# A change to a kernel

A Trainium2 kernel in raw Bass. Each change is traced through the code before it is run; then its result is given, and at the end why.

## The inputs

From the reference program:

~~~python
kernel_name = 'mk_audio_tower_d1_tok_audfeat768_r4_9b4633'
~~~

The reference program's inputs, by name, type and shape:

~~~text
x: float32 [32, 125, 192]
L0_attn_W_down: float32 [192, 192]
L0_attn_b_down: float32 [192]
L0_attn_Wq: float32 [192, 192]
L0_attn_Wk: float32 [192, 192]
L0_attn_Wv: float32 [192, 192]
L0_attn_Wo: float32 [192, 192]
L0_attn_W1: float32 [3, 64, 64]
L0_attn_b1: float32 [3, 1, 64]
L0_attn_ttt_g: float32 [3, 64]
L0_attn_ttt_b: float32 [3, 64]
L0_attn_lr_w: float32 [192, 3]
L0_attn_lr_b: float32 [3]
L0_attn_post_g: float32 [192]
L0_attn_post_b: float32 [192]
L0_attn_norm_g: float32 [192]
L0_attn_norm_b: float32 [192]
L0_attn_W_up: float32 [192, 192]
L0_attn_b_up: float32 [192]
L0_ffn_router_w: float32 [8, 192]
L0_ffn_probe_w: float32 [24, 192]
L0_ffn_router_emb: float32 [8, 24]
L0_ffn_fatigue: float32 [8]
L0_ffn_energy: float32 [8]
L0_ffn_w_fast1: float32 [8, 192, 768]
L0_ffn_w_slow1: float32 [8, 192, 768]
L0_ffn_h_fast1: float32 [8, 192, 768]
L0_ffn_m_gate1: float32 [8]
L0_ffn_b1: float32 [8, 768]
L0_ffn_w_fast2: float32 [8, 768, 192]
L0_ffn_w_slow2: float32 [8, 768, 192]
L0_ffn_h_fast2: float32 [8, 768, 192]
L0_ffn_m_gate2: float32 [8]
L0_ffn_b2: float32 [8, 192]
~~~

## The kernel

This version passes the check below. Parts that the changes do not touch are left out, as marked.

~~~python
from contextlib import ExitStack
import concourse.bass as bass
from concourse import mybir
from concourse.bass import IndirectOffsetOnAxis, ds
F32 = mybir.dt.float32
I32 = mybir.dt.int32
ALU = mybir.AluOpType
ACT = mybir.ActivationFunctionType
AX = mybir.AxisListType
def audio_tower_kernel(nc, io, out):
    B, T_IN, D = io["x"].shape
    SEG = 128
    S = SEG // 2
    H, HD = io["L0_attn_ttt_g"].shape
    E, _, HID = io["L0_ffn_w_fast1"].shape
    DR = io["L0_ffn_probe_w"].shape[0]
    P = 128
    NT = B * S // P
    R = B * H
    KB = D - P
    S_IN = (T_IN + 1) // 2
    BLK = 8
    NB = S // BLK
    G4 = 4
    NG = B * S // 512
    with ExitStack() as ctx:
        def sb(name, shape, dt=F32):
            return ctx.enter_context(nc.sbuf_tensor(name, shape, dt))
        def dram(name, shape, dt=F32):
            return nc.dram_tensor(name, shape, dt, kind="Internal").ap()
        sems = {}
        def sem(name):
            sems[name] = ctx.enter_context(nc.semaphore(name))
            return sems[name]
        arena = sb("arena", [P, 48128])
        at = 0
        def cut(n):
            nonlocal at
            at += n
            return arena[:, at - n:at]
        X = cut(NT * D)
        KQM = cut(R * 2 * S)
        GW = cut(R * HD)
        CC = cut(S * HD)
        MN = cut(S * 2 * BLK)
# ... lines 46 to 51 left out
        hTa = W2[:, 2 * NT * P:3 * NT * P]
        hTb = W2[0:KB + 1, 3 * NT * P:4 * NT * P]
        vk = W2[:, 0:NT * D].rearrange("p (i d) -> p i d", d=D)
        Wd = [GW[:, 0:D], GW[KB:P, D:2 * D]]
        Wkq = [GW[:, 384:768].rearrange("p (h c e) -> p h c e", h=H, c=2),
               GW[0:KB, 768:1152].rearrange("p (h c e) -> p h c e", h=H, c=2)]
        NQV = 2 * D + H
        Wqv = [GW[:, 1152:1152 + NQV], GW[0:KB + 1, 1152 + NQV:1152 + 2 * NQV]]
        qst = GW[:, 2048:2048 + 4 * D].rearrange("p (i d) -> p i d", d=D)
        xT_sb = [KQM[:, k * 2 * P:(k + 1) * 2 * P] for k in range(2)]
        Sm = [KQM[:, 512 + k * P:512 + (k + 1) * P] for k in range(2)]
        Ex = [KQM[:, 768 + k * P:768 + (k + 1) * P] for k in range(2)]
        ExT = [KQM[:, 1024 + k * P:1024 + (k + 1) * P] for k in range(2)]
        kqm = KQM.rearrange("p (r c t) -> p r c t", c=2, t=S)
        gw = GW.rearrange("p (r e) -> p r e", e=HD)
# ... lines 67 to 69 left out
        cc = CC[0:R, :].rearrange("p (t e) -> p t e", e=HD)
        PRS = sb("PRS", [P, 2 * 14 * HD])
        PR = [PRS[:, 14 * HD * k:14 * HD * (k + 1)].rearrange("p (n e) -> p n e", e=HD) for k in range(2)]
        Gst = sb("Gst", [R, 4, HD])
        U = sb("U", [R, 2, HD])
        JK = sb("JK", [R, HD])
        PG = sb("PG", [R, HD])
        PC = sb("PC", [R, HD])
        Wv_ = sb("Wv_", [R, HD])
        M2 = sb("M2", [R, 2, HD])
        MY = sb("MY", [R, 2, 2 * BLK])
        sc = sb("sc", [R, 8])
        usum = sb("usum", [R, 2])
        UC = sb("UC", [R, HD])
        y1 = sb("y1", [R, 2])
        eta96 = sb("eta96", [R, S])
# ... lines 86 to 88 left out
        ident = sb("ident", [P, P])
# ... lines 90 to 101 left out
        etal = sb("etal", [P, H, NT])
        etaT = CC[0:H * NT, NT * D:NT * D + P]
        w0h = sb("w0h", [HD, H, HD])
# ... lines 105 to 108 left out
        def tiles(region, at, n, w=D):
            return [region[:, at + w * k:at + w * (k + 1)] for k in range(n)]
        ZS = tiles(X, 0, 5)
        TN = tiles(X, 960, 2)
        XN = tiles(X, 1344, 3)
# ... lines 114 to 116 left out
        QR = tiles(MN, 512, 2)
# ... lines 118 to 120 left out
        SQ = PRS[:, 768:768 + D]
# ... lines 122 to 124 left out
        emb = sb("emb", [E, DR + 4])
        enT = sb("enT", [DR, E])
        rw = sb("rw", [E, D])
        pw = sb("pw", [DR, D])
        ones8 = sb("ones8", [E, P])
        dg8 = sb("dg8", [E, E])
        dgj = sb("dgj", [E, DR])
        Wr = sb("Wr", [P, 2, 2 * E + DR])
        NR = 2 * E + DR
        LG = CC[:, NT * D:NT * (D + NR)].rearrange("p (i n) -> p i n", n=NR)
# ... lines 135 to 139 left out
        KH = HID // P
# ... lines 141 to 143 left out
        TK = 2
        SLOTS = TK * B * S // P + E
        NI = NT * E
        ka = 0
        def kcut(n):
            nonlocal ka
            ka += n
            return KQM[:, ka - n:ka]
        def rv(n=E):
            return kcut(NT * n).rearrange("p (i e) -> p i e", e=n)
# ... lines 154 to 173 left out
        def gcut(n):
            nonlocal ga
            ga += n
            return GW[:, ga - n:ga]
# ... lines 178 to 185 left out
        XG = [gcut(2 * P) for k in range(4)]
        xgT = gcut(2 * P)
        RL = gcut(HID)
        HT2 = gcut(HID)
        YO = [gcut(D) for k in range(4)]
# ... lines 191 to 195 left out
        bank = [ctx.enter_context(nc.psum_tensor(f"bank{k}", [P, 512], F32)) for k in range(8)]
# ... lines 197 to 202 left out
        consts = sem("consts")
# ... lines 204 to 222 left out
        hmix_st = sem("hmix_st")
        xnT_done = sem("xnT_done")
        xnT_out = sem("xnT_out")
        hd_done = sem("hd_done")
# ... lines 227 to 229 left out
        k_out = sem("k_out")
        q_out = sem("q_out")
        qv_done = sem("qv_done")
        qt_out = sem("qt_out")
        vk_out = sem("vk_out")
        q_st = [sem(f"q_st{k}") for k in range(4)]
        eta_done = sem("eta_done")
        eta_out = sem("eta_out")
        gram_done = sem("gram_done")
        km_out = sem("km_out")
        qm_out = sem("qm_out")
# ... lines 241 to 243 left out
        w0_out = sem("w0_out")
        b0_out = sem("b0_out")
        gw_rep = sem("gw_rep")
        km_st = sem("km_st")
        mn_zero = sem("mn_zero")
        mn_in = sem("mn_in")
        mne_out = sem("mne_out")
        eta_in = sem("eta_in")
# ... lines 252 to 254 left out
        rt_prep = sem("rt_prep")
        rt_sq = sem("rt_sq")
        rt_mm = sem("rt_mm")
# ... lines 258 to 324 left out
        r_out = sem("r_out")
        my_out = sem("my_out")
        m2_out = sem("m2_out")
        pr_out = sem("pr_out")
        g_out = sem("g_out")
        g_in = [sem(f"g_in{k}") for k in range(4)]
        grp_done = sem("grp_done")
        far_done = sem("far_done")
        far_out = sem("far_out")
        a_in = [sem(f"a_in{t}") for t in range(BLK)]
        block = ctx.enter_context(nc.Block())
        SC = float(D) ** -0.5
        FAR0 = 9
        RD = {"nsq": 2, "cnt": 20, "d": 21, "B": 43}
        @block.gpsimd
        def _(eng):
            eng.memset(ident[:, :], 0.0).then_inc(consts, 1)
            eng.memset(maskbd[:, :], 0.0).then_inc(consts, 1)
            eng.memset(negc[:, :], -1.0).then_inc(consts, 1)
            eng.wait_ge(consts, 3)
            eng.affine_select(out=ident[:, :], in_=ident[:, :], compare_op=ALU.not_equal, fill=1.0,
                              base=0, pattern=[[-1, P]], channel_multiplier=1).then_inc(consts, 1)
            eng.wait_ge(consts, 4)
            eng.memset(maskbd[0:S, S:P], -1e30).then_inc(consts, 1)
            eng.memset(maskbd[S:P, 0:S], -1e30).then_inc(consts, 1)
            eng.wait_ge(consts, 6)
            eng.affine_select(out=negc[:, :], in_=negc[:, :], compare_op=ALU.is_ge, fill=0.0,
                              base=0, pattern=[[1, S]], channel_multiplier=-1).then_inc(consts, 1)
            eng.memset(MN, 0.0).then_inc(mn_zero, 1)
            eng.wait_ge(mn_zero, 1)
            eng.memset(W1B[KB:P, :], 0.0).then_inc(w1b_zero, 1)
            eng.wait_ge(w1b_zero, 1)
            na = 0
            for c in range(4):
                e2 = slice(2 * c, 2 * c + 2)
                eng.wait_ge(w_sc, 8 * (c + 1))
                for n in ("w_fast1", "h_fast1"):
                    w = io["L0_ffn_" + n]
                    eng.dma_start(w1a[:, e2, :], w[e2, 0:P, :].rearrange("e p n -> p e n"), accum_op=ALU.add).then_inc(w_acc, 16)
                    eng.dma_start(w1b[0:KB, e2, :], w[e2, P:D, :].rearrange("e p n -> p e n"), accum_op=ALU.add).then_inc(w_acc, 16)
                    na += 32
                    eng.wait_ge(w_acc, na)
# ... lines 367 to 375 left out
            def y_tile(i):
                k = i % 2
                eng.wait_ge(qr_in[k], 16 * (i // 2 + 1))
                eng.tensor_tensor(QR[k], QR[k], btok[:, :], ALU.add).then_inc(qb_out, 1)
                eng.wait_ge(zn_out, i + 1)
                eng.tensor_tensor(ZS[i % 5], ZS[i % 5], gtok[:, :], ALU.mult).then_inc(yg_out, 1)
                eng.wait_ge(yg_out, i + 1)
                eng.wait_ge(qb_out, i + 1)
                eng.tensor_tensor(ZS[i % 5], ZS[i % 5], QR[k], ALU.add).then_inc(y_out, 1)
# ... lines 385 to 405 left out
            def gather(s):
                if s >= 4:
                    eng.wait_ge(xgT_done, s - 3)
                eng.indirect_dma_start(out=XG[s % 4][:, 0:D], out_offset=None, in_=xn_d,
                                       in_offset=IndirectOffsetOnAxis(ap=idx[:, s:s + 1], axis=0)).then_inc(xg_in[s % 4], 16)
            def add(s):
                eng.wait_ge(yo_out, s + 1)
                if s >= 1:
                    eng.wait_ge(y_add, 16 * s)
                eng.indirect_dma_start(out=acc_d, out_offset=IndirectOffsetOnAxis(ap=idx[:, s:s + 1], axis=0), in_=YO[s % 4],
                                       in_offset=None, compute_op=ALU.add).then_inc(y_add, 16)
# ... lines 417 to 428 left out
        CONSTS = 7
        @block.sync
        def _(eng):
# ... lines 432 to 455 left out
            eng.dma_start(emb[:, 0:DR], io["L0_ffn_router_emb"]).then_inc(rt_in, 16)
            eng.dma_start(rw[:, :], io["L0_ffn_router_w"]).then_inc(rt_in, 16)
            eng.dma_start(pw[:, :], io["L0_ffn_probe_w"]).then_inc(rt_in, 16)
            for c, n in enumerate(("post_g", "post_b", "norm_g", "norm_b")):
                for k in range(2):
                    eng.dma_start(gcol[:, k, c:c + 1], io["L0_attn_" + n][KB * k:KB * k + P].rearrange("(k o) -> k o", o=1)).then_inc(rt_in, 16)
            for k in range(2):
                eng.dma_start(mg[:, k, :], io[f"L0_ffn_m_gate{k + 1}"].partition_broadcast(P)).then_inc(rt_in, 16)
            eng.dma_start(ebias[:, :], io["L0_ffn_energy"].partition_broadcast(P)).then_inc(rt_in, 16)
            eng.dma_start(fat[:, :], io["L0_ffn_fatigue"].partition_broadcast(P)).then_inc(rt_in, 16)
            eng.wait_ge(w1b_zero, 1)
            eng.dma_start(W1B[KB:KB + 1, :], io["L0_ffn_b1"].rearrange("e (o n) -> o (e n)", o=1)).then_inc(rt_in, 16)
            for c in range(4):
                e2 = slice(2 * c, 2 * c + 2)
                eng.dma_start(w1a[:, e2, :], io["L0_ffn_w_slow1"][e2, 0:P, :].rearrange("e p n -> p e n")).then_inc(w1_in, 16)
                eng.dma_start(w1b[0:KB, e2, :], io["L0_ffn_w_slow1"][e2, P:D, :].rearrange("e p n -> p e n")).then_inc(w1_in, 16)
            eng.wait_ge(h_out, NT)
            eng.dma_start(hmix_d.rearrange("(i p) d -> p i d", p=P), hmix).then_inc(hmix_st, 16)
            for i in range(NT):
                eng.wait_ge(qt_out, i + 1)
                eng.dma_start(q_d[i * P:(i + 1) * P, :], qst[:, i % 4, :]).then_inc(q_st[i % 4], 16)
            eng.wait_ge(hmix_st, 16)
            eng.wait_ge(eta_out, 1)
            eng.dma_start(eta96[:, :], etaT).then_inc(eta_in, 16)
            def spread(J):
                eng.wait_ge(far_out, 4 * (J + 1))
                if J >= 2:
                    eng.wait_ge(grp_done, BLK * (J - 1) + 6)
                for t in range(BLK):
                    eng.dma_start(ablk[J % 2][:, HD * t:HD * (t + 1)], far_sb[t:R:32, :]).then_inc(a_in[t], 16)
            for q in range(6):
                eng.wait_ge(km_out, 4 * (q + 1))
                eng.dma_start(km_d[:, 16 * q:16 * (q + 1), :], kqm[HD:P, 16 * q:16 * (q + 1), 0, :]).then_inc(km_st, 16)
                if 4 * q + 3 >= FAR0 > 4 * q - 1:
                    spread(0)
                if q == 2:
                    cdv = c_d.rearrange("(i p) d -> p i d", p=P)
                    for k in range(2):
# ... lines 494 to 500 left out
            eng.wait_ge(km_st, 16 * 6)
            eng.wait_ge(mn_zero, 1)
            for J in range(NB):
                n = min(2 * BLK, S - BLK * J)
                eng.dma_start(mn[:, BLK * J:BLK * (J + 1), 0:n],
                              km_d[BLK * J:BLK * (J + 1), :, BLK * J:BLK * J + n].rearrange("s r w -> r s w")).then_inc(mn_in, 16)
            for t in range(S):
                eng.wait_ge(g_out, t + 1)
                eng.dma_start(GW[HD + t:HD + t + 1, :], Gst[:, t % 4, :]).then_inc(g_in[t % 4], 16)
                J = t // BLK
                if t % BLK == 6 and J < NB - 1:
# ... lines 512 to 543 left out
        NW = 7 * 2 + 1 + 2
        @block.tensor
        def _(eng):
            eng.wait_ge(consts, CONSTS)
            def xT(i):
                eng.wait_ge(x_in[i // 4], 32)
                if i >= 2:
                    eng.wait_ge(xT_out, i - 1)
                eng.transpose(bank[i % 2][:, 0:P], xs[:, i, 0:P], ident[:, :])
                eng.transpose(bank[i % 2][:, P:2 * P], xs[:, i, KB:D], ident[:, :]).then_inc(xT_done, 1)
            def scores(i):
                eng.wait_ge(xT_out, i + 1)
                if i >= 2:
                    eng.wait_ge(mx_out, i - 1)
                ps = bank[2 + i % 2][:, 0:P]
                xa, xb = xT_sb[i % 2][:, 0:P], xT_sb[i % 2][KB:P, P:2 * P]
                eng.matmul(ps, xa, xa, start=True, stop=False)
                eng.matmul(ps, xb, xb, start=False, stop=True).then_inc(s_done, 1)
            def eT(i):
                eng.wait_ge(exp_out, i + 1)
                if i >= 2:
                    eng.wait_ge(eT_out, i - 1)
                eng.transpose(bank[4 + i % 2][:, 0:P], Ex[i % 2], ident[:, :]).then_inc(eT_done, 1)
            def mix(i):
                eng.wait_ge(eT_out, i + 1)
                if i >= 2:
                    eng.wait_ge(h_out, i - 1)
                eng.matmul(bank[6 + i % 2][:, 0:D], ExT[i % 2], xs[:, i, :], start=True, stop=True).then_inc(o_done, 1)
# ... lines 572 to 580 left out
            def xnT(i):
                eng.wait_ge(xn_out, i + 1)
                if i >= 2:
                    eng.wait_ge(xnT_out, i - 1)
                eng.transpose(bank[i % 2][:, 0:P], xs[:, i, 0:P], ident[:, :])
                eng.transpose(bank[i % 2][:, P:2 * P], xs[:, i, KB:D], ident[:, :]).then_inc(xnT_done, 1)
            def down(g):
                eng.wait_ge(xnT_out, 4 * (g + 1))
                if g == 0:
                    eng.wait_ge(w_in, 16 * NW)
                if g >= 1:
                    eng.wait_ge(hT_out, 2 * g)
                tiles = slice(4 * g, 4 * g + 4)
                for m, (a, b) in enumerate(((0, P), (P, D))):
                    ps = bank[2 + m][0:b - a, :]
                    eng.matmul(ps, Wd[0][:, a:b], xnTs[:, tiles, 0, :], start=True, stop=False)
                    eng.matmul(ps, Wd[1][:, a:b], xnTs[KB:P, tiles, 1, :], start=False, stop=True).then_inc(hd_done, 1)
            for i in range(NT):
                xnT(i)
                if i % 4 == 3:
                    down(i // 4)
            def kq(n):
                g, h = divmod(n, H)
                eng.wait_ge(hT_out, 2 * (g + 1))
                if n >= 2:
                    eng.wait_ge(k_out, n - 1)
                    eng.wait_ge(q_out, n - 1)
                cols = slice(512 * g, 512 * (g + 1))
                ps = bank[4 + n % 2]
                eng.matmul(ps[:, :], Wkq[0][:, h, :, :].rearrange("p c e -> p (c e)"), hTa[:, cols], start=True, stop=False)
                eng.matmul(ps[:, :], Wkq[1][:, h, :, :].rearrange("p c e -> p (c e)"), hTb[0:KB, cols], start=False, stop=True).then_inc(kq_done, 1)
            def qv(i):
                if i == 0:
                    eng.wait_ge(wprep, 4)
                if i >= 2:
                    eng.wait_ge(qt_out, i - 1)
                    eng.wait_ge(vk_out, i - 1)
                cols = slice(P * i, P * (i + 1))
                ps = bank[6 + i % 2][:, 0:NQV]
                eng.matmul(ps, hTa[:, cols], Wqv[0], start=True, stop=False)
                eng.matmul(ps, hTb[:, cols], Wqv[1], start=False, stop=True).then_inc(qv_done, 1)
            for g in range(NG):
                for h in range(H):
                    kq(H * g + h)
                for i in range(4 * g, 4 * g + 4):
                    qv(i)
            eng.wait_ge(vk_out, NT)
            eng.transpose(bank[0][0:H * NT, 0:P], etal[:, :, :].rearrange("p h i -> p (h i)"), ident[:, :]).then_inc(eta_done, 1)
            def grams(n):
                if n == 0:
                    eng.wait_ge(k_out, H * NG)
                    eng.wait_ge(q_out, H * NG)
                ps = bank[1 + n % 3]
                if n >= 3:
                    eng.wait_ge(qm_out, n - 2)
                for j in range(4):
                    mm = eng.matmul(ps[0:S, P * j:P * (j + 1)], kqm[0:HD, 4 * n + j, 0, :],
                                    kqm[0:HD, 4 * n + j, :, :].rearrange("p c t -> p (c t)"), start=True, stop=True)
                mm.then_inc(gram_done, 1)
            def far(J, part, span=16):
                K = HD + BLK * max(0, J - 1)
                for j in range(span * part, min(span * (part + 1), R)):
                    b, h = divmod(j, H)
                    row = 32 * h + b
                    if j % 24 == 0 and J >= 1:
                        eng.wait_ge(far_out, 4 * (J - 1) + j // 24 + 1)
                    mm = eng.matmul(bank[4 + b // 8][32 * h:32 * h + 32, HD * (b % 8):HD * (b % 8 + 1)],
                                    kqm[0:K, row, 0:2, :].rearrange("p c t -> p (c t)")[:, BLK * J:BLK * J + 32],
                                    gw[0:K, row, :], start=True, stop=True)
                    if j % 24 == 23:
                        mm.then_inc(far_done, 1)
            idr = ident[0:R, 0:R]
            def open_z(J):
                eng.matmul(bank[J % 2][0:R, :], idr, b0r[:, :].unsqueeze(1).broadcast_to([R, BLK, HD]),
                           start=True, stop=False, skip_group_check=True)
            eng.wait_ge(rt_prep, 5)
            eng.transpose(bank[6][0:DR, 0:E], emb[:, 0:DR], ident[0:E, 0:E]).then_inc(rt_mm, 1)
            for n in range(4):
                grams(n)
            eng.wait_ge(rt_prep, 6)
            for k in range(2):
                ch = slice(KB * k, KB * k + P)
                o = NR * k
                eng.matmul(bank[7][:, o:o + E], rw[:, ch], ident[0:E, 0:E], start=True, stop=False, skip_group_check=True)
                eng.matmul(bank[7][:, o:o + E], ones8[:, :], dg8[:, :], start=False, stop=True, skip_group_check=True)
                eng.matmul(bank[7][:, o + E:o + 2 * E], pw[:, ch], enT[:, :], start=True, stop=True, skip_group_check=True)
                eng.matmul(bank[7][:, o + 2 * E:o + NR], pw[:, ch], ident[0:DR, 0:DR], start=True, stop=True,
                           skip_group_check=True).then_inc(rt_mm, 1)
            for n in range(4, FAR0 + 1):
                grams(n)
            eng.wait_ge(gw_rep, 3)
            eng.wait_ge(rt_prep, 7)
            for part in range(6):
                far(0, part)
            for n in range(FAR0 + 1, R // 4):
                grams(n)
            eng.wait_ge(b0_out, 3)
            eng.wait_ge(eta_out, 1)
            open_z(0)
            for t in range(BLK):
                eng.wait_ge(a_in[t], 16)
            eng.matmul(bank[0][0:R, :], idr, ablk[0], start=False, stop=False, skip_group_check=True).then_inc(grp_done, 1)
            SPAN = 20
            for t in range(S - 2):
# ... lines 685 to 790 left out
            def x_T(s, k, g):
                eng.wait_ge(xg_in[k], 16 * (g + 1))
                eng.transpose(bank[4][:, 0:P], XG[k][:, 0:P], ident[:, :])
                eng.transpose(bank[4][:, P:2 * P], XG[k][:, P:2 * P], ident[:, :]).then_inc(xgT_done, 1)
            def layer1(s):
                e = eng.value_load(ex[0:1, ds(s, 1)], min_val=0, max_val=E - 1)
                eng.wait_ge(xgT_out, s + 1)
                for m in range(2):
                    ps = bank[m][:, 0:HID // 2]
                    o = HID // 2 * m
                    eng.matmul(ps, xgT[:, 0:P], W1A[:, ds(e * HID + o, HID // 2)], start=True, stop=False)
                    eng.matmul(ps, xgT[:, P:2 * P], W1B[:, ds(e * HID + o, HID // 2)], start=False, stop=True).then_inc(l1_done, 1)
            def layer2(s):
                e = eng.value_load(ex[0:1, ds(s, 1)], min_val=0, max_val=E - 1)
                if not (isinstance(s, int) and s == 0):
                    eng.wait_ge(yb_out, s)
                eng.wait_ge(hid_out, 2 * s + 2)
                for c in range(KH):
                    mm = eng.matmul(bank[7][:, 0:D], HT2[:, P * c:P * (c + 1)], W2[:, ds(e * (KH * D) + D * c, D)],
                                    start=c == 0, stop=c == KH - 1)
                mm.then_inc(l2_done, 1)
            def hid_T(s):
                eng.wait_ge(relu_out, 2 * s + 2)
                for c in range(KH):
                    mm = eng.transpose(bank[5 + c // 3][:, P * (c % 3):P * (c % 3 + 1)], RL[:, P * c:P * (c + 1)], ident[:, :])
                    if c % 3 == 2:
                        mm.then_inc(hid_done, 1)
            def slots(g, first, last):
                for k in range(4):
                    s = 4 * g + k
                    layer1(s)
                    if not (last and k == 3):
                        x_T(s + 1, (k + 1) % 4, g + (k + 1) // 4)
                    if not (first and k == 0):
                        layer2(s - 1)
                    hid_T(s)
# ... lines 827 to 833 left out
        def _(eng):
# ... lines 835 to 857 left out
            for i in range(NT):
                eng.wait_ge(xnT_done, i + 1)
                eng.activation(xnTs[:, i, :, :], bank[i % 2][:, 0:2 * P].rearrange("p (c t) -> p c t", c=2), ACT.Copy).then_inc(xnT_out, 1)
                if i % 4 == 3:
                    g = i // 4
                    cols = slice(512 * g, 512 * (g + 1))
                    eng.wait_ge(hd_done, 2 * g + 2)
                    eng.activation(hTa[:, cols], bank[2][:, :], ACT.Silu, bias=bdc[:, 0:1]).then_inc(hT_out, 1)
                    eng.activation(hTb[0:KB, cols], bank[3][0:KB, :], ACT.Silu, bias=bdc[0:KB, 1:2]).then_inc(hT_out, 1)
            for g in range(NG):
                for n in range(H * g, H * g + H):
                    h = n % H
                    eng.wait_ge(kq_done, n + 1)
                    eng.activation(kqm[0:HD, 32 * h + 8 * g:32 * h + 8 * g + 8, 0, :],
                                   bank[4 + n % 2][0:HD, :].rearrange("p (r t) -> p r t", t=S), ACT.Copy).then_inc(k_out, 1)
                for i in range(4 * g, 4 * g + 4):
                    eng.wait_ge(qv_done, i + 1)
                    if i >= 4:
                        eng.wait_ge(q_st[i % 4], 16 * (i // 4))
                    eng.activation(qst[:, i % 4, :], bank[6 + i % 2][:, 0:D], ACT.Copy).then_inc(qt_out, 1)
            eng.wait_ge(eta_done, 1)
            eng.activation(etaT, bank[0][0:H * NT, 0:P], ACT.Sigmoid).then_inc(eta_out, 1)
            eng.wait_ge(w0_out, 3)
            for k in range(4):
                eng.wait_ge(q_st[k], 16 * NT // 4)
            for h in range(H):
                eng.activation(gw[0:HD, 32 * h:32 * h + 32, :],
                               w0h[:, h, :].unsqueeze(1).broadcast_to([HD, 32, HD]), ACT.Copy).then_inc(gw_rep, 1)
            EV = [3, 4, 5, 6]
            def far_evac(J, k):
                eng.wait_ge(far_done, 4 * J + k + 1)
                if J >= 1:
                    for t in range(BLK):
                        eng.wait_ge(a_in[t], 16 * J)
                eng.activation(far_sb[:, 512 * k:512 * (k + 1)], bank[4 + k][0:R, :], ACT.Copy).then_inc(far_out, 1)
            for n in range(R // 4):
                eng.wait_ge(gram_done, n + 1)
                eng.activation(kqm[HD:P, 4 * n:4 * n + 4, 0, :],
                               bank[1 + n % 3][0:S, :].rearrange("p (r c t) -> p r c t", c=2, t=S)[:, :, 0, :],
                               ACT.Copy, scale=-1.0, bias=-1.0).then_inc(km_out, 1)
                if n == FAR0:
                    for k in range(4):
                        far_evac(0, k)
            HH = HID // 2
            pieces = []
            for e in range(E):
# ... lines 904 to 931 left out
            def sd(ready, n, k, i, eps, done):
                eng.wait_ge(ready, i + 1)
                eng.activation(mvs[:, k, i % 3, 2:3], mvs[:, k, i % 3, 1:2], ACT.Sqrt, bias=epsc[:, eps:eps + 1]).then_inc(done, 1)
# ... lines 935 to 973 left out
            def x_out(s):
                eng.wait_ge(xgT_done, s + 1)
                if not (isinstance(s, int) and s == 0):
                    eng.wait_ge(l1_done, 2 * s)
                eng.activation(xgT, bank[4][:, 0:2 * P], ACT.Copy).then_inc(xgT_out, 1)
            def square(s):
                if not (isinstance(s, int) and s == 0):
                    eng.wait_ge(l2_done, s)
                for m in range(2):
                    eng.wait_ge(hid_done, 2 * s + m + 1)
                    eng.activation(HT2[:, HH * m:HH * (m + 1)], bank[5 + m][:, 0:HH], ACT.Square).then_inc(hid_out, 1)
# ... lines 985 to 991 left out
        @block.vector
        def _(eng):
            eng.memset(X, 0.0).then_inc(x_zero, 1)
            for k in range(2):
                eng.memset(PR[k][:, :, :], 0.0)
            eng.memset(epsc[:, 1:2], 1e-6)
            eng.memset(epsc[:, 0:1], 1e-5).then_inc(wprep, 1)
            eng.memset(hTb[KB:KB + 1, :], 1.0).then_inc(wprep, 1)
            eng.memset(Wqv[1][KB:KB + 1, :], 0.0).then_inc(wprep, 1)
            for j in range(NT + 3):
                if 0 <= j - 1 < NT:
# ... lines 1003 to 1006 left out
                    if i == 0:
                        eng.wait_ge(consts, CONSTS)
                    eng.tensor_tensor_reduce(Sm[i % 2], bank[2 + i % 2][:, 0:P], maskbd[:, :], 1.0, -3e38,
                                             ALU.add, ALU.max, rowm[:, i:i + 1]).then_inc(mx_out, 1)
# ... lines 1011 to 1045 left out
            eng.wait_ge(rows_in, 16 * 7)
            eng.tensor_reduce(w0m[:, :], w0h[:, :, :], AX.X, ALU.add).then_inc(w0_out, 1)
            eng.tensor_reduce(b0m[:, 0:1], b0r[:, :], AX.X, ALU.add).then_inc(b0_out, 1)
            eng.tensor_tensor(g2r[:, :], g2r[:, :], g2r[:, :], ALU.mult)
            eng.wait_ge(w0_out, 1)
            eng.tensor_scalar(w0m[:, :], w0m[:, :], -1.0 / HD, None, ALU.mult).then_inc(w0_out, 1)
            eng.wait_ge(b0_out, 1)
            eng.tensor_scalar(b0m[:, 1:2], b0m[:, 0:1], -1.0 / HD, None, ALU.mult).then_inc(b0_out, 1)
            eng.wait_ge(w0_out, 2)
            eng.tensor_tensor(w0h[:, :, :], w0h[:, :, :], w0m[:, :].unsqueeze(2).broadcast_to([HD, H, HD]), ALU.add).then_inc(w0_out, 1)
            eng.wait_ge(b0_out, 2)
            eng.tensor_scalar(b0r[:, :], b0r[:, :], b0m[:, 1:2], None, ALU.add).then_inc(b0_out, 1)
            eng.wait_ge(w_in, 16 * NW)
            for a, n in ((0, P), (1, KB)):
                w = Wqv[a][0:n, D:2 * D].rearrange("p (h e) -> p h e", h=H)
                ins = eng.tensor_tensor(w, w, Wkq[a][:, :, 0, :], ALU.subtract)
            ins.then_inc(wprep, 1)
            for g in range(NG):
                for n in range(H * g, H * g + H):
                    h = n % H
                    eng.wait_ge(kq_done, n + 1)
                    eng.tensor_copy(kqm[0:HD, 32 * h + 8 * g:32 * h + 8 * g + 8, 1, :],
                                    bank[4 + n % 2][HD:P, :].rearrange("p (r t) -> p r t", t=S)).then_inc(q_out, 1)
                for i in range(4 * g, 4 * g + 4):
                    eng.wait_ge(qv_done, i + 1)
                    if i == 0:
                        eng.wait_ge(hd_done, 2 * NG)
                    eng.wait_ge(qt_out, i + 1)
                    eng.tensor_copy(etal[:, :, i], bank[6 + i % 2][:, 2 * D:NQV])
                    eng.tensor_tensor(vk[:, i, :], btok[:, :], bank[6 + i % 2][:, D:2 * D], ALU.subtract).then_inc(vk_out, 1)
            b0v = b0t[:, :].rearrange("p (h e) -> p h e", h=H)
            eng.wait_ge(vk_out, NT)
            for n in range(R // 4):
                eng.wait_ge(gram_done, n + 1)
                eng.wait_ge(km_out, n + 1)
                eng.scalar_tensor_tensor(kqm[HD:P, 4 * n:4 * n + 4, 1, :],
                                         bank[1 + n % 3][0:S, :].rearrange("p (r c t) -> p r c t", c=2, t=S)[:, :, 1, :],
                                         1.0, negc[:, :].unsqueeze(1).broadcast_to([S, 4, S]),
                                         ALU.add, ALU.mult).then_inc(qm_out, 1)
                if n < 4:
                    v = vk[:, 4 * n:4 * n + 4, :]
                    eng.tensor_tensor(v, v, gtok[:, :].unsqueeze(1).broadcast_to([P, 4, D]), ALU.mult).then_inc(c_chain, 1)
                elif n < 8:
                    q = n - 4
# ... lines 1090 to 1098 left out
                    eng.wait_ge(c_chain, 9)
                    eng.tensor_tensor(v, v, cmean[:, 24 * q:24 * q + 24].unsqueeze(2).broadcast_to([P, 24, HD]),
                                      ALU.subtract).then_inc(c_out, 1)
                if n == 1:
                    eng.wait_ge(rt_mm, 1)
                    eng.tensor_copy(enT[:, :], bank[6][0:DR, 0:E]).then_inc(rt_prep, 1)
                if n == 5:
                    eng.wait_ge(rt_mm, 3)
                    eng.tensor_copy(Wr[:, :, :].rearrange("p c n -> p (c n)"), bank[7][:, 0:2 * NR]).then_inc(rt_prep, 1)
                if n == 12:
                    eng.wait_ge(c_out, 2)
                    eng.tensor_reduce(cmean[:, 0:H], b0v, AX.X, ALU.add).then_inc(b0t_out, 1)
# ... lines 1111 to 1113 left out
                if n == 14:
                    eng.wait_ge(b0t_out, 2)
                    eng.tensor_tensor(b0v, b0v, cmean[:, 0:H].unsqueeze(2).broadcast_to([P, H, HD]), ALU.subtract).then_inc(b0t_out, 1)
            eng.wait_ge(eta_in, 16)
            eng.tensor_scalar(eta96[:, :], eta96[:, :], 1.0 / HD, None, ALU.mult).then_inc(mne_out, 1)
            eng.wait_ge(mne_out, 1)
            eng.wait_ge(mn_in, 16 * NB)
            eng.tensor_tensor(mn, mn, eta96[:, :].unsqueeze(2).broadcast_to([R, S, 2 * BLK]), ALU.mult).then_inc(mne_out, 1)
            eng.wait_ge(mne_out, 2)
            eng.wait_ge(c_in, 16 * H)
            def z_next(t):
                J, i = divmod(t, BLK)
                z = bank[J % 2][0:R, HD * i:HD * (i + 1)]
                eng.wait_ge(grp_done, max(1, t))
                if t == 0:
                    eng.tensor_scalar(U[:, 0, :], z, 1.0, None, ALU.mult, ALU.add, accum_out=usum[:, 0:1]).then_inc(u_out, 1)
                    return
                ip = (t - 1) % BLK
                eng.wait_ge(m2_out, t)
                eng.scalar_tensor_tensor(U[:, t % 2, :], M2[:, (t - 1) % 2, :], MY[:, (t - 1) % 2, ip + 1:ip + 2], z,
                                         ALU.mult, ALU.add, accum_out=usum[:, t % 2:t % 2 + 1]).then_inc(u_out, 1)
# ... lines 1135 to 1174 left out
            def inv(k, i):
                nri[0] += 1
                eng.reciprocal(mvs[:, k, i % 3, 3:4], mvs[:, k, i % 3, 2:3]).then_inc(ri_out, 1)
                eng.wait_ge(ri_out, nri[0])
                return mvs[:, k, i % 3, 0:1], mvs[:, k, i % 3, 3:4]
            nst = [0]
            def stat(k, i, src, done):
                nst[0] += 1
                eng.bn_stats(s6[:, k, :], src).then_inc(st_a, 1)
                eng.wait_ge(st_a, nst[0])
                eng.bn_aggr(mvs[:, k, i % 3, 0:2], s6[:, k, :]).then_inc(done, 1)
# ... lines 1186 to 1243 left out
            def step(ins):
                nd[0] += 1
                ins.then_inc(rt_dve, 1)
                eng.wait_ge(rt_dve, nd[0])
            def bc(t, n=E):
                return t.unsqueeze(2).broadcast_to([P, NT, n])
# ... lines 1250 to 1320 left out
            def relu(s):
                for m in range(2):
                    eng.wait_ge(l1_done, 2 * s + m + 1)
                    if m == 0 and not (isinstance(s, int) and s == 0):
                        eng.wait_ge(hid_done, 2 * s)
                    eng.tensor_scalar(RL[:, HID // 2 * m:HID // 2 * (m + 1)], bank[m][:, 0:HID // 2], 0.0, None, ALU.max).then_inc(relu_out, 1)
            def y_evac(s, k, g):
                e = eng.value_load(ex[0:1, ds(s, 1)], min_val=0, max_val=E - 1)
                if not (isinstance(g, int) and g == 0):
                    eng.wait_ge(y_add, 64 * g)
                eng.wait_ge(l2_done, s + 1)
                eng.tensor_tensor(YO[k], bank[7][:, 0:D], b2r[:, ds(e * D, D)], ALU.add).then_inc(yb_out, 1)
                eng.wait_ge(yb_out, s + 1)
                eng.tensor_scalar(YO[k], YO[k], gates[:, ds(s, 1)], None, ALU.mult).then_inc(yo_out, 1)
            def results(g, last):
                for k in range(4):
                    if not (last and k == 3):
                        relu(4 * g + k + 1)
                    y_evac(4 * g + k, k, g)
# ... lines 1340 to 1345 left out
def kernel(**inputs):
# ... lines 1347 to 1351 left out
    for name, a in inputs.items():
        a = np.ascontiguousarray(a)
        arrays["in_" + name] = a
        io[name] = nc.dram_tensor("in_" + name, a.shape, mybir.dt.from_np(a.dtype), kind="ExternalInput").ap()
    B, T, D = inputs["x"].shape
    out = nc.dram_tensor("out_0", (B, (T + 3) // 4 * 2, D), F32, kind="ExternalOutput").ap()
# ... lines 1358 to 1361 left out
~~~

## The check

Each version is built for the chip and then run in the instruction-level simulator with its race detector on. The run must end, and the outputs must be finite and agree with the reference within bounds. A version can fail by a data race, a semaphore race, a deadlock, NaN or inf, wrong values, a read of memory that it has not written, or a refusal by the build. The simulator fills memory that was never written with NaN and refuses most reads of bytes that still belong to an earlier tile. The race detector takes semaphore waits and drains, with what follows from them, as order. Queue order serves between TensorE's matmuls and transposes, except in the row-tile case below; on another engine it does not order a compute instruction's write after an earlier compute instruction's read, whatever the distance. It also counts as data races, when nothing orders them, two engines on one PSUM bank and 32-partition quadrant, reads included; two matmuls from different row tiles of one tiling mode into one bank and quadrant; and two Pool instructions in which different Q7 cores both read or both write the same 16 partitions, the cores being counted from each operand's start partition. A wait on an engine's compute instruction covers its earlier compute instructions. Most reads of SBUF or PSUM bytes last written under another tensor's name are refused, padding included.

## Change 1, to the kernel above

~~~diff
--- before.py
+++ after.py
@@ -52,12 +52,8 @@
         hTa = W2[:, 2 * NT * P:3 * NT * P]
         hTb = W2[0:KB + 1, 3 * NT * P:4 * NT * P]
         vk = W2[:, 0:NT * D].rearrange("p (i d) -> p i d", d=D)
-        Wd = [GW[:, 0:D], GW[KB:P, D:2 * D]]
-        Wkq = [GW[:, 384:768].rearrange("p (h c e) -> p h c e", h=H, c=2),
-               GW[0:KB, 768:1152].rearrange("p (h c e) -> p h c e", h=H, c=2)]
-        NQV = 2 * D + H
-        Wqv = [GW[:, 1152:1152 + NQV], GW[0:KB + 1, 1152 + NQV:1152 + 2 * NQV]]
-        qst = GW[:, 2048:2048 + 4 * D].rearrange("p (i d) -> p i d", d=D)
+        Wd = [MN[:, 0:D], MN[KB:P, D:2 * D]]
+        qst = X[:, 0:4 * D].rearrange("p (i d) -> p i d", d=D)
         xT_sb = [KQM[:, k * 2 * P:(k + 1) * 2 * P] for k in range(2)]
         Sm = [KQM[:, 512 + k * P:512 + (k + 1) * P] for k in range(2)]
         Ex = [KQM[:, 768 + k * P:768 + (k + 1) * P] for k in range(2)]
@@ -70,6 +66,10 @@
         cc = CC[0:R, :].rearrange("p (t e) -> p t e", e=HD)
         PRS = sb("PRS", [P, 2 * 14 * HD])
         PR = [PRS[:, 14 * HD * k:14 * HD * (k + 1)].rearrange("p (n e) -> p n e", e=HD) for k in range(2)]
+        Wkq = [PRS[:, 0:2 * D].rearrange("p (h c e) -> p h c e", h=H, c=2),
+               PRS[0:KB, 2 * D:4 * D].rearrange("p (h c e) -> p h c e", h=H, c=2)]
+        NQV = 2 * D + H
+        Wqv = [PRS[:, 4 * D:4 * D + NQV], PRS[0:KB + 1, 4 * D + NQV:4 * D + 2 * NQV]]
         Gst = sb("Gst", [R, 4, HD])
         U = sb("U", [R, 2, HD])
         JK = sb("JK", [R, HD])
@@ -325,6 +325,7 @@
         r_out = sem("r_out")
         my_out = sem("my_out")
         m2_out = sem("m2_out")
+        pr_zero = sem("pr_zero")
         pr_out = sem("pr_out")
         g_out = sem("g_out")
         g_in = [sem(f"g_in{k}") for k in range(4)]
@@ -334,7 +335,6 @@
         a_in = [sem(f"a_in{t}") for t in range(BLK)]
         block = ctx.enter_context(nc.Block())
         SC = float(D) ** -0.5
-        FAR0 = 9
         RD = {"nsq": 2, "cnt": 20, "d": 21, "B": 43}
         @block.gpsimd
         def _(eng):
@@ -350,10 +350,16 @@
             eng.wait_ge(consts, 6)
             eng.affine_select(out=negc[:, :], in_=negc[:, :], compare_op=ALU.is_ge, fill=0.0,
                               base=0, pattern=[[1, S]], channel_multiplier=-1).then_inc(consts, 1)
-            eng.memset(MN, 0.0).then_inc(mn_zero, 1)
-            eng.wait_ge(mn_zero, 1)
+            eng.wait_ge(consts, 7)
             eng.memset(W1B[KB:P, :], 0.0).then_inc(w1b_zero, 1)
             eng.wait_ge(w1b_zero, 1)
+            eng.wait_ge(w0_out, 3)
+            for h in range(H):
+                eng.tensor_copy(gw[0:HD, 32 * h:32 * h + 32, :],
+                                w0h[:, h, :].unsqueeze(1).broadcast_to([HD, 32, HD])).then_inc(gw_rep, 1)
+            eng.wait_ge(gw_rep, 3)
+            eng.wait_ge(hd_done, 2 * NG)
+            eng.memset(MN, 0.0).then_inc(mn_zero, 1)
             na = 0
             for c in range(4):
                 e2 = slice(2 * c, 2 * c + 2)
@@ -474,20 +480,19 @@
             for i in range(NT):
                 eng.wait_ge(qt_out, i + 1)
                 eng.dma_start(q_d[i * P:(i + 1) * P, :], qst[:, i % 4, :]).then_inc(q_st[i % 4], 16)
-            eng.wait_ge(hmix_st, 16)
-            eng.wait_ge(eta_out, 1)
-            eng.dma_start(eta96[:, :], etaT).then_inc(eta_in, 16)
             def spread(J):
                 eng.wait_ge(far_out, 4 * (J + 1))
                 if J >= 2:
                     eng.wait_ge(grp_done, BLK * (J - 1) + 6)
                 for t in range(BLK):
                     eng.dma_start(ablk[J % 2][:, HD * t:HD * (t + 1)], far_sb[t:R:32, :]).then_inc(a_in[t], 16)
+            spread(0)
+            eng.wait_ge(hmix_st, 16)
+            eng.wait_ge(eta_out, 1)
+            eng.dma_start(eta96[:, :], etaT).then_inc(eta_in, 16)
             for q in range(6):
                 eng.wait_ge(km_out, 4 * (q + 1))
                 eng.dma_start(km_d[:, 16 * q:16 * (q + 1), :], kqm[HD:P, 16 * q:16 * (q + 1), 0, :]).then_inc(km_st, 16)
-                if 4 * q + 3 >= FAR0 > 4 * q - 1:
-                    spread(0)
                 if q == 2:
                     cdv = c_d.rearrange("(i p) d -> p i d", p=P)
                     for k in range(2):
@@ -599,6 +604,18 @@
                 xnT(i)
                 if i % 4 == 3:
                     down(i // 4)
+            eng.wait_ge(rt_prep, 5)
+            eng.transpose(bank[6][0:DR, 0:E], emb[:, 0:DR], ident[0:E, 0:E]).then_inc(rt_mm, 1)
+            def router():
+                eng.wait_ge(rt_prep, 6)
+                for k in range(2):
+                    ch = slice(KB * k, KB * k + P)
+                    o = NR * k
+                    eng.matmul(bank[7][:, o:o + E], rw[:, ch], ident[0:E, 0:E], start=True, stop=False, skip_group_check=True)
+                    eng.matmul(bank[7][:, o:o + E], ones8[:, :], dg8[:, :], start=False, stop=True, skip_group_check=True)
+                    eng.matmul(bank[7][:, o + E:o + 2 * E], pw[:, ch], enT[:, :], start=True, stop=True, skip_group_check=True)
+                    eng.matmul(bank[7][:, o + 2 * E:o + NR], pw[:, ch], ident[0:DR, 0:DR], start=True, stop=True,
+                               skip_group_check=True).then_inc(rt_mm, 1)
             def kq(n):
                 g, h = divmod(n, H)
                 eng.wait_ge(hT_out, 2 * (g + 1))
@@ -622,17 +639,17 @@
             for g in range(NG):
                 for h in range(H):
                     kq(H * g + h)
+                if g == 0:
+                    router()
+                    eng.wait_ge(rt_prep, 7)
                 for i in range(4 * g, 4 * g + 4):
                     qv(i)
-            eng.wait_ge(vk_out, NT)
-            eng.transpose(bank[0][0:H * NT, 0:P], etal[:, :, :].rearrange("p h i -> p (h i)"), ident[:, :]).then_inc(eta_done, 1)
             def grams(n):
+                ps = bank[n % 4]
                 if n == 0:
-                    eng.wait_ge(k_out, H * NG)
-                    eng.wait_ge(q_out, H * NG)
-                ps = bank[1 + n % 3]
-                if n >= 3:
-                    eng.wait_ge(qm_out, n - 2)
+                    eng.wait_ge(eta_out, 1)
+                if n >= 4:
+                    eng.wait_ge(qm_out, n - 3)
                 for j in range(4):
                     mm = eng.matmul(ps[0:S, P * j:P * (j + 1)], kqm[0:HD, 4 * n + j, 0, :],
                                     kqm[0:HD, 4 * n + j, :, :].rearrange("p c t -> p (c t)"), start=True, stop=True)
@@ -642,6 +659,11 @@
                 for j in range(span * part, min(span * (part + 1), R)):
                     b, h = divmod(j, H)
                     row = 32 * h + b
+                    if j == 0 and J == 0:
+                        eng.wait_ge(qt_out, NT)
+                        eng.wait_ge(vk_out, NT)
+                        eng.wait_ge(k_out, H * NG)
+                        eng.wait_ge(q_out, H * NG)
                     if j % 24 == 0 and J >= 1:
                         eng.wait_ge(far_out, 4 * (J - 1) + j // 24 + 1)
                     mm = eng.matmul(bank[4 + b // 8][32 * h:32 * h + 32, HD * (b % 8):HD * (b % 8 + 1)],
@@ -653,29 +675,18 @@
             def open_z(J):
                 eng.matmul(bank[J % 2][0:R, :], idr, b0r[:, :].unsqueeze(1).broadcast_to([R, BLK, HD]),
                            start=True, stop=False, skip_group_check=True)
-            eng.wait_ge(rt_prep, 5)
-            eng.transpose(bank[6][0:DR, 0:E], emb[:, 0:DR], ident[0:E, 0:E]).then_inc(rt_mm, 1)
-            for n in range(4):
-                grams(n)
-            eng.wait_ge(rt_prep, 6)
-            for k in range(2):
-                ch = slice(KB * k, KB * k + P)
-                o = NR * k
-                eng.matmul(bank[7][:, o:o + E], rw[:, ch], ident[0:E, 0:E], start=True, stop=False, skip_group_check=True)
-                eng.matmul(bank[7][:, o:o + E], ones8[:, :], dg8[:, :], start=False, stop=True, skip_group_check=True)
-                eng.matmul(bank[7][:, o + E:o + 2 * E], pw[:, ch], enT[:, :], start=True, stop=True, skip_group_check=True)
-                eng.matmul(bank[7][:, o + 2 * E:o + NR], pw[:, ch], ident[0:DR, 0:DR], start=True, stop=True,
-                           skip_group_check=True).then_inc(rt_mm, 1)
-            for n in range(4, FAR0 + 1):
-                grams(n)
             eng.wait_ge(gw_rep, 3)
-            eng.wait_ge(rt_prep, 7)
             for part in range(6):
                 far(0, part)
-            for n in range(FAR0 + 1, R // 4):
+            eng.wait_ge(vk_out, NT)
+            eng.transpose(bank[0][0:H * NT, 0:P], etal[:, :, :].rearrange("p h i -> p (h i)"), ident[:, :]).then_inc(eta_done, 1)
+            for n in range(R // 4):
                 grams(n)
             eng.wait_ge(b0_out, 3)
             eng.wait_ge(eta_out, 1)
+            eng.wait_ge(pr_zero, 2)
+            eng.wait_ge(km_out, R // 4)
+            eng.wait_ge(qm_out, R // 4)
             open_z(0)
             for t in range(BLK):
                 eng.wait_ge(a_in[t], 16)
@@ -875,14 +886,6 @@
                     if i >= 4:
                         eng.wait_ge(q_st[i % 4], 16 * (i // 4))
                     eng.activation(qst[:, i % 4, :], bank[6 + i % 2][:, 0:D], ACT.Copy).then_inc(qt_out, 1)
-            eng.wait_ge(eta_done, 1)
-            eng.activation(etaT, bank[0][0:H * NT, 0:P], ACT.Sigmoid).then_inc(eta_out, 1)
-            eng.wait_ge(w0_out, 3)
-            for k in range(4):
-                eng.wait_ge(q_st[k], 16 * NT // 4)
-            for h in range(H):
-                eng.activation(gw[0:HD, 32 * h:32 * h + 32, :],
-                               w0h[:, h, :].unsqueeze(1).broadcast_to([HD, 32, HD]), ACT.Copy).then_inc(gw_rep, 1)
             EV = [3, 4, 5, 6]
             def far_evac(J, k):
                 eng.wait_ge(far_done, 4 * J + k + 1)
@@ -890,14 +893,17 @@
                     for t in range(BLK):
                         eng.wait_ge(a_in[t], 16 * J)
                 eng.activation(far_sb[:, 512 * k:512 * (k + 1)], bank[4 + k][0:R, :], ACT.Copy).then_inc(far_out, 1)
+            for k in range(4):
+                eng.wait_ge(q_st[k], 16 * NT // 4)
+            for k in range(4):
+                far_evac(0, k)
+            eng.wait_ge(eta_done, 1)
+            eng.activation(etaT, bank[0][0:H * NT, 0:P], ACT.Sigmoid).then_inc(eta_out, 1)
             for n in range(R // 4):
                 eng.wait_ge(gram_done, n + 1)
                 eng.activation(kqm[HD:P, 4 * n:4 * n + 4, 0, :],
-                               bank[1 + n % 3][0:S, :].rearrange("p (r c t) -> p r c t", c=2, t=S)[:, :, 0, :],
+                               bank[n % 4][0:S, :].rearrange("p (r c t) -> p r c t", c=2, t=S)[:, :, 0, :],
                                ACT.Copy, scale=-1.0, bias=-1.0).then_inc(km_out, 1)
-                if n == FAR0:
-                    for k in range(4):
-                        far_evac(0, k)
             HH = HID // 2
             pieces = []
             for e in range(E):
@@ -992,8 +998,6 @@
         @block.vector
         def _(eng):
             eng.memset(X, 0.0).then_inc(x_zero, 1)
-            for k in range(2):
-                eng.memset(PR[k][:, :, :], 0.0)
             eng.memset(epsc[:, 1:2], 1e-6)
             eng.memset(epsc[:, 0:1], 1e-5).then_inc(wprep, 1)
             eng.memset(hTb[KB:KB + 1, :], 1.0).then_inc(wprep, 1)
@@ -1060,12 +1064,17 @@
                 w = Wqv[a][0:n, D:2 * D].rearrange("p (h e) -> p h e", h=H)
                 ins = eng.tensor_tensor(w, w, Wkq[a][:, :, 0, :], ALU.subtract)
             ins.then_inc(wprep, 1)
+            eng.wait_ge(rt_mm, 1)
+            eng.tensor_copy(enT[:, :], bank[6][0:DR, 0:E]).then_inc(rt_prep, 1)
             for g in range(NG):
                 for n in range(H * g, H * g + H):
                     h = n % H
                     eng.wait_ge(kq_done, n + 1)
                     eng.tensor_copy(kqm[0:HD, 32 * h + 8 * g:32 * h + 8 * g + 8, 1, :],
                                     bank[4 + n % 2][HD:P, :].rearrange("p (r t) -> p r t", t=S)).then_inc(q_out, 1)
+                if g == 0:
+                    eng.wait_ge(rt_mm, 3)
+                    eng.tensor_copy(Wr[:, :, :].rearrange("p c n -> p (c n)"), bank[7][:, 0:2 * NR]).then_inc(rt_prep, 1)
                 for i in range(4 * g, 4 * g + 4):
                     eng.wait_ge(qv_done, i + 1)
                     if i == 0:
@@ -1075,11 +1084,14 @@
                     eng.tensor_tensor(vk[:, i, :], btok[:, :], bank[6 + i % 2][:, D:2 * D], ALU.subtract).then_inc(vk_out, 1)
             b0v = b0t[:, :].rearrange("p (h e) -> p h e", h=H)
             eng.wait_ge(vk_out, NT)
+            eng.wait_ge(qv_done, NT)
+            for k in range(2):
+                eng.memset(PR[k][:, :, :], 0.0).then_inc(pr_zero, 1)
             for n in range(R // 4):
                 eng.wait_ge(gram_done, n + 1)
                 eng.wait_ge(km_out, n + 1)
                 eng.scalar_tensor_tensor(kqm[HD:P, 4 * n:4 * n + 4, 1, :],
-                                         bank[1 + n % 3][0:S, :].rearrange("p (r c t) -> p r c t", c=2, t=S)[:, :, 1, :],
+                                         bank[n % 4][0:S, :].rearrange("p (r c t) -> p r c t", c=2, t=S)[:, :, 1, :],
                                          1.0, negc[:, :].unsqueeze(1).broadcast_to([S, 4, S]),
                                          ALU.add, ALU.mult).then_inc(qm_out, 1)
                 if n < 4:
@@ -1099,12 +1111,6 @@
                     eng.wait_ge(c_chain, 9)
                     eng.tensor_tensor(v, v, cmean[:, 24 * q:24 * q + 24].unsqueeze(2).broadcast_to([P, 24, HD]),
                                       ALU.subtract).then_inc(c_out, 1)
-                if n == 1:
-                    eng.wait_ge(rt_mm, 1)
-                    eng.tensor_copy(enT[:, :], bank[6][0:DR, 0:E]).then_inc(rt_prep, 1)
-                if n == 5:
-                    eng.wait_ge(rt_mm, 3)
-                    eng.tensor_copy(Wr[:, :, :].rearrange("p c n -> p (c n)"), bank[7][:, 0:2 * NR]).then_inc(rt_prep, 1)
                 if n == 12:
                     eng.wait_ge(c_out, 2)
                     eng.tensor_reduce(cmean[:, 0:H], b0v, AX.X, ALU.add).then_inc(b0t_out, 1)
~~~

### Trace

1. Hunks in order.
- Views: `Wd` moves from GW to MN columns 0:384, `qst` from GW to X columns 0:768, `Wkq` and `Wqv` from GW to PRS.
- New semaphore `pr_zero`; `FAR0` removed.
- gpsimd: the early MN memset goes; after W1B come a wait on `w0_out` 3, three `gw` copies, waits on `gw_rep` 3 and `hd_done` 2*NG, then the MN memset.
- sync: `spread(0)` moves ahead of the eta load.
- tensor: the router transposes and matmuls move ahead; `far(0)` precedes the eta transpose and all grams; grams rotate over banks 0..3.
- scalar: gw copies removed; far_evac(0) comes before the eta sigmoid.
- vector: PR memset moves after the qv loop; enT and Wr copies move earlier.

2. Sizes. D = 192 (KB = 64), H = 3, HD = 64, S = 64, R = 96, B = 32, NT = 16, NG = 4. NQV = 387. PRS is 2*14*64 = 1792 columns. Wqv ends at 4*192 + 2*387 = 1542, so it fits. X is NT*D = 3072 columns, and qst needs 768. MN is 64*16 = 1024 columns, and Wd needs 384. GW holds 96*64 = 6144. All views are in range.

3. Does `SQ = PRS[:, 768:960]` collide with Wqv at 768..1155? Its user is not printed; its place beside ZS, TN and XN and the `rt_sq` name leave its time unknown. ZS, TN and XN sit in X and belong to the later token phase. If SQ belongs to the router preparation (`rt_sq`), it would run early. The use lies in omitted lines, so this stays unproved.

4. Who loads the weights? The DMA lines for Wd, Wkq and Wqv (432 to 455) are omitted and count into `w_in`, 16*NW. They write through the view names, so they now land in MN and PRS. The former PR memset at the vector's head is gone, so it no longer writes PRS under those loads. `Wqv[1][KB:KB + 1, :]` is zeroed by the vector under wprep; an eta bias row may be loaded there too, in the omitted lines. The Wd destination in MN: the early MN memset is gone too. It now follows `hd_done` 8, the last down matmul. That closes the Wd reads.

5. MN memset against its next writer. Sync waits `mn_zero` 1 before `mn_in`. That holds. `QR` in MN is later. The old sequence had `w1b_zero` after `mn_zero`; now `wait_ge(consts, 7)` stands there.

6. Pool gw copies: `gw[0:HD, ...]` covers all 6144 columns of GW, partitions 0..63. Earlier readers of GW were Wd, Wkq, Wqv and qst, all moved out. Is w0h complete? `w0_out` 3 is the third vector increment, following `rows_in`. The operands are SBUF, so Pool may read and write them. The tensor waits `gw_rep` 3 before far. GW partitions 64.. are written by g_in DMAs later. Does anything else live in GW earlier? Omitted lines 67 to 69 could hold one; nothing printed says so.

7. Does Pool deadlock? It waits `w0_out` 3, from the vector after the attention loop and LN work; `w0_out` needs `rows_in` from sync, and the work before it needs other loads. Then `hd_done` 8, from tensor. Sync meanwhile waits `w1b_zero` 1, which Pool increments before the new waits. Sync then waits h_out, then qt_out. Pool's w_acc work follows the memset and needs `w_sc` from scalar in `pieces`, later than grams. No cycle here.

8. qst in X. X holds the embedded input `xs` presumably (X memset, `xs[:, i, :]`); the view's line is omitted. x_zero memset of X suggests padded xs. Who reads xs last? `xnT(i)` transposes `xs[:, i, 0:P]` up to i = 15. The first qst write, by scalar, waits `qv_done` 1. qv(0) follows all xnT and down in the TensorE queue, and a wait covers earlier instructions. So the xs reads by TensorE are done. hmix: sync stores `hmix` to hmix_d, waited only as `hmix_st` 16 after the q stores. If hmix is a view of X, that DMA read would race with the qst writes at i = 0.

9. Where is hmix? Its definition is omitted (lines 46 to 51). The store is issued after `h_out` NT and before the q_d loop. The reading through `mix`: `bank[6]` is evacuated on h_out, while the scalar/vector normalisation writes xn (`xn_out`), transposed from `xs`. So xs is overwritten in place by the normalised value, and hmix must be a separate buffer from it, since it is stored raw while xn is produced with no `hmix_st` wait shown. W2 is a candidate: hTa at 2*NT*P = 4096 onward and vk at 0:3072. W2's columns 3072..4096 are xnTs's range or so; xnTs is NT*2*128 = 4096 columns at 0, which vk overwrites after `hd_done`. CC is S*HD = 4096 columns: etaT sits at `NT*D:NT*D + P`, exactly after 3072 columns, so CC[:, 0:3072] fits hmix, and LG also starts at NT*D. The old sync order waited `hmix_st` before the eta load and later c_in into CC. This points to CC.

10. q_st: the scalar waits `q_st[i % 4]` for i >= 4 before rewriting a slot, and all four at 64 before far_evac. The far_evac target `far_sb` is in omitted lines; the retained q_st waits suggest a dependence on q staging storage. If far_sb lies in X, columns 0:2048, the q_st wait covers it: the waits come before `far_evac(0, k)`.

11. Router early. TensorE's `transpose(bank[6]...)` follows all down work. Previous users of bank 6: mix, evacuated by h_out. TensorE passed xnT(15) needing `xn_out` 16, whose chain follows h_out for all tiles. `rt_prep` 5 comes from the vector's or another engine's unprinted work (1011 to 1045), before `rows_in`, or from scalar. The same value was needed before, at a point preceding grams, and the vector then had no rt_prep increments printed before n == 1. If some rt_prep increments were produced after the qv loop, the new place would hang; the printed parts of the vector's and scalar's loops show none. Count: 5, enT 6, Wr 7. Consistent.

12. Router trace: vector waits `rt_mm` 1, copies enT, then kq evacuations for g = 0 (kq_done 1..3). TensorE does kq(0), kq(1), kq(2) (the last needs q_out 1), then router: rt_prep 6, two more rt_mm, total 3. Vector copies Wr, rt_prep 7. TensorE waits 7 before qv(0), which uses bank 6 and then bank 7 at i = 1. That closes both bank reuses: enT's read of bank 6 precedes rt_prep 6. Vector's wprep increment precedes the enT wait, so `wprep` 4 is reachable.

13. Could TensorE's wait on rt_prep 5 block the vector's earlier work? The vector's `w_in` wait and rows do not need TensorE. No cycle.

14. far(0) banks 4..7. The tensor waits qt_out 16, vk_out 16, k_out 12, q_out 12, closing all evacuations of banks 4 to 7. K = HD for J = 0, partitions 0..63 only; the rhs is gw. The moving/stationary slice `BLK*J:BLK*J+32` takes c = 0, t = 0..31, partition-limited to HD, all written by k_out. far_done counts 4, far_evac takes them.

15. `bank[0]` eta transpose after far: last use of bank 0 was xnT(14), evacuated on xnT_out, implied by hT_out 8. `vk_out` NT covers etal. etaT in CC: the sigmoid on scalar after far_evac, needs eta_done. If hmix is in CC 0:3072, etaT does not touch it. Sync's spread(0) waits far_out 4, reachable since far_evac precedes everything else. `ablk` destinations may be in omitted storage. If ablk lay in CC or W2 over hmix or hT, moving spread ahead of the hmix wait could matter; not printed. Earlier it was issued after n = 9, after all qv too, so only the hmix wait differs.

16. grams: n = 0 waits eta_out, freeing bank 0; banks 1, 2, 3: bank 1's xnT(15) and banks 2, 3's hT reads are finished by hT_out 8. n = 4 waits qm_out 1, which follows km_out 1. Both engines release the bank. Scalar and vector on the same bank are ordered by `km_out` n+1. The scalar reading bank n % 4 while TensorE writes the next bank is disjoint.

17. kqm upper partitions: km written to partitions 64..127 while TensorE reads only 0:HD. `xT_sb`, Sm, Ex users are long past.

18. PR memset: after vk_out NT and qv_done NT, covering TensorE reads of Wqv, and Wkq by queue order; the vector's own Wqv subtraction fed TensorE under wprep. pr_zero 2 is waited by TensorE before open_z; later PR users go through chains after that. Vector's later writes of PR after its own memset: z chain follows grp_done from TensorE, which waited pr_zero 2.

19. open_z(0) on bank 0, formerly not a gram bank: now n = 20 was the last bank-0 gram, and `km_out` 24, `qm_out` 24 close it and bank 1 for open_z(1).

20. Forecast: every printed reuse is closed. The riskiest new access is scalar's qst write into X, closed against xs reads by `eng.wait_ge(qv_done, i + 1)`; hmix and SQ placement remain unseen. A pass is the likelier outcome, with a data race as the alternative.

Verdict before the run: it passes the check (chance of passing: 76 in 100).

### Result

The version passed the check.

## Why change 1 passed

A near version failed with a data race:

~~~text
PsumBankConflict: PSUM bank conflict (core 0): PE WRITE(bank0) and the earlier Activation READ(bank0) both use PSUM bank 0, partitions 0-31, and nothing orders them: the earlier instruction is Activation instruction #128 and engine PE is only synchronized with Activation instructions through #127.
Prior Instruction I-4933 : ACT Activation wait:S[gram_done]>=21 out=[dt.float32@arena_set+3093504:[[48128, 64], [128, 4], [1, 64]]] in=[dt.float32@bank0_set:[[512, 64], [128, 4], [1, 64]], -1, -1, 0] func=ActivationFunctionType.Copy  update:S[km_out]++1
[cut]
~~~

From that version to this one:

~~~diff
--- before.py
+++ after.py
@@ -686,4 +686,6 @@
             eng.wait_ge(eta_out, 1)
             eng.wait_ge(pr_zero, 2)
+            eng.wait_ge(km_out, R // 4)
+            eng.wait_ge(qm_out, R // 4)
             open_z(0)
             for t in range(BLK):
~~~

The easiest place to break was `open_z(0)`, which writes `bank[0]`. The change turned the gram banks from `1 + n % 3` into `n % 4`, so bank 0 became a gram bank. Grams 0, 4, ..., 20 land there, and `grams(23)`, the last, waits only `qm_out` 20, which covers gram 19. Nothing before `open_z(0)` then ordered gram 20's two readers. `b0_out`, `eta_out` and `pr_zero` are all raised before the gram loops on the scalar and vector engines.

The added `eng.wait_ge(km_out, R // 4)` and `eng.wait_ge(qm_out, R // 4)`, both 24, hold TensorE until every gram has been read.

The near version lacks exactly these two lines. Its message names a PE write of bank 0 against the Activation read that waits `gram_done` 21 and raises `km_out`: this is gram 20's evacuation, one past the last instruction PE knew of. The vector read of gram 20 was equally uncovered (likely; the message does not name it).

In the passing kernel before the change, `1 + n % 3` kept grams off bank 0. The rule comes from the check's text and the message. The Trainium skill's PSUM page agrees: a TensorE write meeting a ScalarE read on one bank and quadrant is a real collision.

On a chip. No chip run of this version is shown, and a pass in the simulator leaves that open.

The trace in hindsight. The forecast was right. Step 19 decided it: gram 20 is the last on bank 0, and counts of 24 on both semaphores close its readers. Step 20 nevertheless named the `qst` write into X as the riskiest access.

One false step: step 15 says "so only the hmix wait differs". The old `spread(0)` ran at q = 2 (11 >= 9 > 7), after the `eta_out` wait, the eta load and the `km_out` 12 wait as well; those no longer precede it.

Steps 3, 4, 8, 9 and 10 rested on left-out lines or guesses (SQ's time of use, the weight loads, `xs`, `hmix`, `far_sb`), as did part of 11 and 15. The pass settles those doubts for the simulator only.

To carry over. When a rotation of PSUM banks is widened to take in a bank that a later TensorE write opens, count which readers the rotation's last wait covers. Before that write the final trips need a wait that covers every reading engine; here `qm_out` 24 covers ScalarE as well, because the vector engine waits `km_out` `n + 1` before each read.
